# A change to a kernel

A Trainium2 kernel in Tile for eight cores. Each change is traced through the code before it is run; then its result is given, and at the end why.

## The inputs

From the reference program:

~~~python
kernel_name = 'mk_macaron_d1_jaxref_r8_3621d6'
_drawn_inputs = setup_float32
def setup_float32(seed: int=0):
    np.random.seed(seed)
    _w = jnp.asarray
    def _L0_attn_setup():
        import jax, jax.numpy as jnp
        import numpy as np
        B, N, DE, H, DH = (2, 128, 128, 16, 64)
        DK = H * DH
        MIN_EXP = -30.0
        EPS = 0.0001
        key = jax.random.key(0)
        ks = jax.random.split(key, 8)
        def g(i, shape, sc=1.0):
            return jax.random.normal(ks[i], shape, jnp.float32) * sc
        freqs = 10000.0 ** (-np.arange(DH // 2, dtype=np.float64) / (DH // 2))
        omega = jnp.asarray(np.tile(freqs[None, :], (H, 1)), jnp.float32)
        return {'x': g(0, (B, N, DE)), 'Wq': g(1, (DE, 2 * DK), 1.0 / np.sqrt(DE)), 'Wk': g(2, (DE, 2 * DK), 1.0 / np.sqrt(DE)), 'Wv': g(3, (DE, 2 * DK), 1.0 / np.sqrt(DE)), 'Wo': g(4, (2 * DK, DE), 1.0 / np.sqrt(2 * DK)), 'omega': omega, 'mu_raw': g(5, (H,)) - 2.0, 'sigma_raw': g(6, (H,)), 'eta_raw': jnp.ones((H,), jnp.float32), 'gamma_raw': jnp.ones((H,), jnp.float32), 'tau': jnp.ones((H,), jnp.float32), 'nu_raw': jnp.ones((H,), jnp.float32) * 4.0}
    _L0_attn_in = _L0_attn_setup()
    def _L0_ffn_setup():
        import jax, jax.numpy as jnp
        import numpy as np
        B, S, D = (4, 256, 128)
        E, K = (8, 2)
        H = 176
        key = jax.random.key(0)
        kx, kr, k1, k2, k3 = jax.random.split(key, 5)
        s = 0.02
        return {'x': jax.random.normal(kx, (B, S, D), dtype=jnp.float32), 'w_router': jax.random.normal(kr, (E, D), dtype=jnp.float32) * s, 'w1': jax.random.normal(k1, (E, D, H), dtype=jnp.float32) * s, 'w2': jax.random.normal(k2, (E, H, D), dtype=jnp.float32) * s, 'w3': jax.random.normal(k3, (E, D, H), dtype=jnp.float32) * s}
    _L0_ffn_in = _L0_ffn_setup()
    _d = {'L0_attn_x': _L0_attn_in['x'], 'L0_attn_Wq': _L0_attn_in['Wq'], 'L0_attn_Wk': _L0_attn_in['Wk'], 'L0_attn_Wv': _L0_attn_in['Wv'], 'L0_attn_Wo': _L0_attn_in['Wo'], 'L0_attn_omega': _L0_attn_in['omega'], 'L0_attn_mu_raw': _L0_attn_in['mu_raw'], 'L0_attn_sigma_raw': _L0_attn_in['sigma_raw'], 'L0_attn_eta_raw': _L0_attn_in['eta_raw'], 'L0_attn_gamma_raw': _L0_attn_in['gamma_raw'], 'L0_attn_tau': _L0_attn_in['tau'], 'L0_attn_nu_raw': _L0_attn_in['nu_raw'], 'L0_ffn_w_router': _L0_ffn_in['w_router'], 'L0_ffn_w1': _L0_ffn_in['w1'], 'L0_ffn_w2': _L0_ffn_in['w2'], 'L0_ffn_w3': _L0_ffn_in['w3']}
    _x0 = _d['L0_attn_x']
    _d['L0_attn_x'] = jax.random.normal(jax.random.fold_in(jax.random.key(0), 1), (8, 512, 128), dtype=_x0.dtype)
    del _x0
    return _d
def setup_float32(seed=0):
    import zlib
    import numpy as np
    out = dict(_drawn_inputs(seed))
    spreads = {'L0_attn_eta_raw': (1.0, 0.6),
     'L0_attn_gamma_raw': (1.0, 0.6),
     'L0_attn_tau': (1.0, 0.2),
     'L0_attn_nu_raw': (4.0, 0.6)}
    factors = {'L0_ffn_w_router': 8.0, 'L0_ffn_w1': 8.0, 'L0_ffn_w2': 8.0, 'L0_ffn_w3': 8.0}
    for name, (base, spread) in spreads.items():
        noise = np.random.default_rng([zlib.crc32(name.encode()), seed]).standard_normal(out[name].shape)
        drawn = base * np.exp(spread * noise) if base else spread * noise
        out[name] = jnp.asarray(drawn.astype(out[name].dtype))
    for name, factor in factors.items():
        out[name] = (out[name] * factor).astype(out[name].dtype)
    return out
def setup_inputs():
    return {k: jnp.asarray(v).astype(jnp.bfloat16) for k, v in setup_float32(0).items()}
~~~

## The kernel

This version passes the check below. Parts that the changes do not touch are left out, as marked.

~~~python
import math
import concourse.bass as bass
import concourse.tile as tile
from concourse import mybir
A = mybir.ActivationFunctionType
O = mybir.AluOpType
F32, BF, F32R, I32 = mybir.dt.float32, mybir.dt.bfloat16, mybir.dt.float32r, mybir.dt.int32
GROUPS = [list(range(8))]
C8 = ("core_a", "core_b", "hbm")
NG = 4
MAGIC = 12582912.0
TWO_PI = 2.0 * math.pi
PI_HI = 6.28125
PI_LO = TWO_PI - PI_HI
def input_shard_spec():
    spec = {"L0_attn_x": (None, C8, None), "L0_attn_omega": (C8, None)}
    for n in ("mu_raw", "sigma_raw", "eta_raw", "gamma_raw", "tau", "nu_raw"):
        spec["L0_attn_" + n] = (C8,)
    return spec
def kernel(tc, ins, outs):
    nc = tc.nc
    V, S, P, T = nc.vector, nc.scalar, nc.gpsimd, nc.tensor
# ... lines 23 to 25 left out
    EN = mybir.EngineType
    ACT, PE_, DVE_, POOL_ = EN.Activation, EN.PE, EN.DVE, EN.Pool
    with ExitStack() as es:
        es.enter_context(tc.manual_schedule(engines={ACT, PE_, DVE_, POOL_}))
        cst = es.enter_context(tc.tile_pool(name="cst", bufs=1))
        wk = es.enter_context(tc.tile_pool(name="wk", bufs=2))
        wk1 = es.enter_context(tc.tile_pool(name="wk1", bufs=1))
        wk3 = es.enter_context(tc.tile_pool(name="wk3", bufs=3))
        px = es.enter_context(tc.tile_pool(name="px", bufs=3, space=bass.MemoryType.PSUM))
        pt = es.enter_context(tc.tile_pool(name="pt", bufs=2, space=bass.MemoryType.PSUM))
        pm = es.enter_context(tc.tile_pool(name="pm", bufs=2, space=bass.MemoryType.PSUM))
        py = es.enter_context(tc.tile_pool(name="py", bufs=1, space=bass.MemoryType.PSUM))
        def mmt(shape, dtype=F32):
            return pm.tile(shape, dtype, name="mm", tag="mm")
        xb = cst.tile([128, NG, 128], BF, name="xb")
        w1 = cst.tile([128, 8, 176], BF, name="w1")
        w3 = cst.tile([128, 8, 176], BF, name="w3")
        w2 = cst.tile([128, 11, 128], BF, name="w2")
        prm = cst.tile([128, 6, 2], BF, name="prm")
        omrow = cst.tile([1, 2, 2, 32], BF, name="omrow")
        wr_b = cst.tile([8, 128], BF, name="wr_b")
        wq = cst.tile([128, 2, 128], BF, name="wq")
        wkk = cst.tile([128, 2, 128], BF, name="wkk")
        wv = cst.tile([128, 2, 128], BF, name="wv")
        wo = cst.tile([128, 2, 128], BF, name="wo")
# ... lines 51 to 53 left out
        def load_param(eng, k):
            eng.dma_start(out=prm[:, k, :], in_=ins["L0_attn_" + names[k]][:].unsqueeze(0).to_broadcast([128, 2]))
# ... lines 56 to 66 left out
        identf = cst.tile([128, 128], F32, name="identf")
        identb = cst.tile([128, 128], BF, name="identb")
# ... lines 69 to 71 left out
        P.affine_select(out=identf[:], in_=identf[:], pattern=[[-1, 128]], compare_op=O.not_equal, fill=1.0, base=0, channel_multiplier=1)
        for k in range(2, 5):
            load_param(nc.gpsimd, k)
        iot = wk.tile([128, 512], I32, name="iot", tag="L")
        sgn = cst.tile([128, 1], F32, name="sgn")
# ... lines 77 to 79 left out
        io = wk.tile([128, 2, 512], I32, name="io", tag="L")
        sel = cst.tile([128, 2, 2], BF, name="sel")
# ... lines 82 to 85 left out
        mhalf = cst.tile([128, 1], F32, name="mhalf")
        V.memset(mhalf[:], -0.5)
        halfpi = cst.tile([128, 1], F32, name="halfpi")
        V.memset(halfpi[:], math.pi / 2)
        onesb = cst.tile([128, 128], BF, name="onesb")
        V.memset(onesb[:], 1.0)
        cen = cst.tile([128, 128], BF, name="cen")
        V.tensor_copy(identb[:], identf[:])
        V.tensor_scalar(cen[:], identf[:], -1.0 / 128.0, None, O.add)
        AX = mybir.AxisListType.X
        def exp_tanh(ex, df):
            S.activation(ex, df, A.Tanh, scale=0.5)
        def exp_of_tanh(ex, tmp):
            V.tensor_scalar(tmp, ex, -1.0, 1.0, O.mult, O.add)
            V.reciprocal(tmp, tmp)
            V.scalar_tensor_tensor(out=ex, in0=ex, scalar=1.0, in1=tmp, op0=O.add, op1=O.mult)
        TSETS = ((0, 2), (2, 5), (5, 8), (8, 11))
        def ffn_experts(n, xTb, gt, wa, wb, finish, po, scl, on_act, idle=None):
            hg = wk.tile([128, 4, 1408], BF, name="f_hg", tag="DG")
            late1, late2 = [], []
            def tr(k, c):
                lo, hi = TSETS[c]
                ph = mmt([128, hi - lo, 128], BF)
                for j in range(lo, hi):
                    T.transpose(ph[:, j - lo, :], hg[:, k, 128 * j : 128 * j + 128], identb[:])
                hT = wk3.tile([128, 3, 128], BF, name="f_hT", bufs=5)
                if on_act(k, c):
                    S.copy(hT[:, 0 : hi - lo, :], ph[:])
                else:
                    V.tensor_copy(hT[:, 0 : hi - lo, :], ph[:])
                late2.append((k, c, hT))
            def w2mm(k, c, hT):
                lo, hi = TSETS[c]
                for j in range(lo, hi):
                    T.matmul(po[0][:, k, :], hT[:, j - lo, :], w2[:, j, :], start=(k == 0 and j == 0), stop=(k == n - 1 and j == 10), skip_group_check=True)
                if c == 3:
                    finish(k, po[0][:, k, :])
            def pgate(c, k):
                if idle and (c, k) == (2, 0):
                    idle()
                pg = pt.tile([128, 352], F32, name="pg", tag="pp")
                T.matmul(pg[:], xTb[:, k, :], wa[:, 2 * c : 2 * c + 2, :].rearrange("p e h -> p (e h)"))
                sg = wk3.tile([128, 352], F32, name="f_sg")
                S.activation(sg[:], pg[:], A.Silu, scale=scl[:, k : k + 1])
                return sg
            items = [(c, k) for k in range(n) for c in range(4)]
            nxt = pgate(*items[0])
            for i, (c, k) in enumerate(items):
                if True:
# ... lines 135 to 137 left out
                    pu = px.tile([128, 352], F32, name="pu", tag="xp")
# ... lines 139 to 164 left out
            yield
        def run(gen):
            for _ in gen:
                pass
        def exchange(dst, src, **pat):
            with tc.collective(replica_groups=GROUPS, shared_outs=[dst], sems=1) as cc:
                inc = cc.remote_dma_broadcast_einops(dst, src, remote_sem=cc.sems[0], **pat)
                cc.wait_inc(cc.sems[0], inc, acquire=[dst])
        dtf = cst.tile([128, 2, 512], F32, name="dtf")
        xTb1 = cst.tile([128, NG, 128], F32R, name="xTb1")
        gt1 = cst.tile([128, NG, 8], F32, name="gt1")
        x1 = cst.tile([128, NG, 128], F32, name="x1")
        wr_ = wk.tile([128, 2, 8, 176], F32R, name="w13r", tag="DG")
        CS = cst.tile([128, 2, 512], BF, name="CS")
        ang = wk1.tile([128, 512], F32, name="ang", tag="M1")
        rn = wk1.tile([128, 512], F32, name="rn", tag="M2")
        mv1 = cst.tile([128, 4, 2], F32, name="mv1")
        rs1 = cst.tile([128, 4], F32, name="rs1")
        st = wk.tile([128, 4, 6], F32, name="ln_st")
# ... lines 184 to 186 left out
        xTr = wk1.tile([128, NG, 128], BF, name="xTr", tag="SQ")
# ... lines 188 to 192 left out
        wrT_b = cst.tile([128, 8], BF, name="wrT_b")
        V.tensor_copy(wrT_b[:], ps[:])
        wrT = cst.tile([128, 8], F32, name="wrT")
        V.tensor_copy(wrT[:], ps[:])
        cenf = cst.tile([128, 128], F32, name="cenf")
        for g in range(NG):
            V.bn_aggr(out=mv1[:, g, :], in_=st[:, g, :])
        V.tensor_scalar(rs1[:], mv1[:, :, 1], 1e-5, None, O.add)
        P.tensor_tensor(out=rs1[:], in0=rs1[:], in1=mhalf[:].to_broadcast([128, 4]), op=O.pow)
        P.iota(iot[:], pattern=[[1, 512]], base=0, channel_multiplier=0)
        pc = px.tile([128, 512], F32, name="pc", tag="xp")
        T.matmul(pc[:], cen[:], xTr[:].rearrange("p g t -> p (g t)"))
        pl = pt.tile([128, NG + 1, 8], F32, name="pl", tag="pp")
        T.matmul(pl[:, NG, :], onesb[:], wrT_b[:])
        for g in range(NG):
            T.matmul(pl[:, g, :], xTr[:, g, :], wrT_b[:])
        warm = px.tile([128, 512], F32, name="warm", tag="xp")
        for _ in range(2):
            T.matmul(warm[:], identb[:], xTr[:].rearrange("p g t -> p (g t)"))
        em = cst.tile([128, 2], F32, name="em")
        ab = cst.tile([128, 4, 2], F32, name="ab")
        S.copy(xTb1[:].rearrange("p g t -> p (g t)"), pc[:])
        for c in range(4):
            P.tensor_copy(wr_[:, 1, 2 * c : 2 * c + 2], w3[:, 2 * c : 2 * c + 2])
        S.activation(em[:], prm[:, 0, :], A.Tanh, scale=0.5)
        S.copy(wr_[:, 0, 0:2], w1[:, 0:2])
        lg = wk.tile([128, 4, 8], F32, name="f_lg")
        top = wk.tile([128, 4, 8], F32, name="f_top")
        ex = wk.tile([128, 4, 8], F32, name="f_ex")
        df = wk.tile([128, 4, 8], F32, name="f_df")
        sm8 = wk.tile([128, 4, 8], F32, name="f_sm8")
        sm1 = wk.tile([128, 4], F32, name="f_sm")
        B8 = [128, 4, 8]
        V.tensor_tensor(out=lg[:], in0=mv1[:, :, 0:1].to_broadcast(B8), in1=pl[:, NG : NG + 1, :].to_broadcast(B8), op=O.mult)
        V.tensor_tensor(out=lg[:], in0=pl[:, 0:NG, :], in1=lg[:], op=O.subtract)
        for g in range(NG):
            V.max(top[:, g, :], lg[:, g, :])
        V.tensor_tensor(out=df[:], in0=lg[:], in1=top[:, :, 0:1].to_broadcast(B8), op=O.subtract)
        V.tensor_tensor(out=df[:], in0=df[:], in1=rs1[:].unsqueeze(2).to_broadcast(B8), op=O.mult)
        exp_tanh(ex[:], df[:])
        V.tensor_copy(wr_[:, 0, 2:4], w1[:, 2:4])
        V.tensor_tensor(out=gt1[:], in0=lg[:], in1=top[:, :, 1:2].to_broadcast(B8), op=O.is_ge)
        exp_of_tanh(ex[:], sm8[:])
        V.reduce_sum(out=sm1[:], in_=ex[:], axis=AX)
        V.tensor_tensor(out=gt1[:], in0=gt1[:], in1=ex[:], op=O.mult)
        V.reciprocal(sm1[:], sm1[:])
        V.scalar_tensor_tensor(out=sm1[:], in0=sm1[:], scalar=0.5, in1=rs1[:], op0=O.mult, op1=O.mult)
        V.tensor_tensor(out=gt1[:], in0=gt1[:], in1=sm1[:].unsqueeze(2).to_broadcast(B8), op=O.mult)
        V.tensor_copy(wr_[:, 0, 4:6], w1[:, 4:6])
        V.tensor_copy(wr_[:, 0, 6:8], w1[:, 6:8])
        om = cst.tile([128, 1], F32, name="om")
        P.iota(io[:, 0, :], pattern=[[-1, 512]], base=384, channel_multiplier=1)
        P.iota(io[:, 1, :], pattern=[[1, 512]], base=0, channel_multiplier=-1)
        P.tensor_copy(cenf[:], cen[:])
        wrTc = cst.tile([128, 8], F32, name="wrTc")
        mu = cst.tile([128, 2], F32, name="mu")
        nmu = cst.tile([128, 2], F32, name="nmu")
        sp = cst.tile([128, 4, 2], F32, name="sp")
        mask = cst.tile([128, 128], F32, name="mask")
        P.memset(mask[:], 0.0)
        P.affine_select(out=mask[:], in_=mask[:], pattern=[[-1, 128]], compare_op=O.is_ge, fill=-1e20, base=0, channel_multiplier=1)
        P.tensor_scalar(dtf[:], io[:], 0.0, None, O.max)
        def gathered(k):
            return (xT0[:, k] if k < 2 else xT1[:, k - 2]).rearrange("p r f -> p (r f)")
        xT0 = cst.tile([128, 2, 8, 64], BF, name="xT0")
        xT1 = cst.tile([128, 6, 8, 64], BF, name="xT1")
        st1 = cst.tile([128, 4, 6], F32, name="st1")
        mvs = cst.tile([128, 4, 2], F32, name="mvs")
        rss = cst.tile([128, 4], F32, name="rss")
        def share(g0, g1, dst):
            n = g1 - g0
            for k in range(g0, g1):
                V.bn_aggr(out=mvs[:, k, :], in_=st1[:, k, :])
            V.tensor_scalar(rss[:, g0:g1], mvs[:, g0:g1, 1], 1e-5, None, O.add)
            P.tensor_tensor(out=rss[:, g0:g1], in0=rss[:, g0:g1], in1=mhalf[:].to_broadcast([128, n]), op=O.pow)
            yield
            xn = wk.tile([128, 3, 128], BF, name="a_xn")
            for k in range(n):
                V.tensor_scalar(xn[:, k, :], x1[:, g0 + k, :], mvs[:, g0 + k, 0:1], rss[:, g0 + k : g0 + k + 1], O.subtract, O.mult)
            yield
            pT = mmt([128, n, 128], BF)
            for k in range(n):
                T.transpose(pT[:, k, :], xn[:, k, :], identb[:])
            yield
            mine = cst.tile([128, 2 * n, 64], BF, name=f"mine{g0}")
            V.tensor_copy(mine[:].rearrange("p b f -> p (b f)"), pT[:].rearrange("p n t -> p (n t)"))
            exchange(dst[:], mine[:], repeat="R p b f -> S p b R f")
        def finish1(k, po):
            V.tensor_tensor(out=x1[:, k, :], in0=po, in1=xb[:, k, :], op=O.add)
            V.bn_stats(out=st1[:, k, :], in_=x1[:, k, :])
        def warmup():
            for _ in range(2):
                T.matmul(warm[:], identb[:], xTr[:].rearrange("p g t -> p (g t)"))
        share0 = share(0, 1, xT0)
        share1 = share(1, 4, xT1)
        e1 = ffn_experts(NG, xTb1, gt1, wr_[:, 0], wr_[:, 1], finish1, [py.tile([128, 4, 128], F32, name="po", tag="yp")], rs1, lambda k, c: k < NG - 1 or c == 0, warmup)
        rmu = cst.tile([128, 2], F32, name="rmu")
        nA = cst.tile([128, 2], F32, name="nA")
        AB = cst.tile([128, 2], F32, name="AB")
        ncoef = cst.tile([128, 2], F32, name="ncoef")
        cz = cst.tile([128, 2], F32, name="cz")
        rc = cst.tile([128, 2], F32, name="rc")
        rc32 = cst.tile([128, 2], F32, name="rc32")
        nrc = cst.tile([128, 2], F32, name="nrc")
        chain = iter((
            lambda: V.tensor_scalar(mu[:], em[:], 0.5, 0.5 + 1e-4, O.mult, O.add),
            lambda: V.tensor_scalar(nmu[:], mu[:], -1.0, None, O.mult),
            lambda: V.reciprocal(rmu[:], mu[:]),
            lambda: V.tensor_scalar(rmu[:], rmu[:], -0.5, None, O.mult),
            lambda: V.tensor_scalar(sp[:], prm[:, 1:5, :], 0.0, None, O.max),
        ))
        def step1(n):
            for _ in range(n):
                next(e1)
                next(chain, lambda: None)()
        cls, tmp = {}, {}
        def tables_a(h, j):
            hs = slice(h, h + 1)
            if j == 0:
                cls[h] = wk.tile([128, 2, 512], F32, name="cl", tag=("RO", "cl")[h])
            P.tensor_scalar(cls[h][:, j, :], dtf[:, j, :], nmu[:, hs], -30.0, O.mult, O.max)
# ... lines 314 to 317 left out
        V.tensor_tensor(out=om[:], in0=pom[:], in1=sgn[:], op=O.mult)
# ... lines 319 to 323 left out
        V.scalar_tensor_tensor(out=ang[:], in0=rn[:], scalar=-PI_HI, in1=ang[:], op0=O.mult, op1=O.add)
# ... lines 325 to 327 left out
        V.scalar_tensor_tensor(out=ang[:], in0=rn[:], scalar=-PI_LO, in1=ang[:], op0=O.mult, op1=O.add)
# ... lines 329 to 339 left out
        M = cst.tile([128, 256], BF, name="M")
        wvT = cst.tile([128, 2, 128], BF, name="wvT")
# ... lines 342 to 361 left out
        EK = cst.tile([128, 2, 512], F32R, name="EK")
        EI = cst.tile([128, 2, 512], F32R, name="EI")
        RT = cst.tile([128, 2, 512], F32, name="RT")
        RA = cst.tile([128, 2, 512], F32, name="RA")
        TT = cst.tile([128, 2, 512], F32, name="TT")
        def tables_e(h):
            cl = cls[h]
            S.activation(EK[:, h, :], cl[:, 1, :], A.Exp)
            S.activation(EI[:, h, :], cl[:, 0, :], A.Exp, scale=-1.0)
        def tables_c(h):
            hs = slice(h, h + 1)
            cl = cls[h]
            e2 = wk.tile([128, 512], F32, name="e2", tag="G")
            S.activation(e2[:], cl[:, 0, :], A.Exp, scale=2.0)
            lv = wk.tile([128, 512], F32, name="lv")
            S.activation(lv[:], e2[:], A.Ln, scale=nA[:, hs], bias=AB[:, hs])
            tmp[h] = (e2, lv)
        def tables_s(h):
            e2, lv = tmp[h]
            P.tensor_tensor(out=e2[:], in0=cls[h][:, 0, :], in1=lv[:], op=O.subtract)
        def tables_b(h):
            hs = slice(h, h + 1)
            e2, lv = tmp[h]
            S.activation(RT[:, h, :], e2[:], A.Exp, bias=nlnu[:, hs])
            P.tensor_copy(RA[:, h, 0:128], RT[:, h, 384:512])
            P.tensor_copy(RA[:, h, 128:512], RT[:, h, 128:512])
        def tables_d(h):
            hs = slice(h, h + 1)
            e2, lv = tmp[h]
            V.tensor_scalar(TT[:, h, :], lv[:], rc32[:, hs], None, O.mult)
            V.scalar_tensor_tensor(out=TT[:, h, 384:512], in0=mask[:], scalar=nrc[:, hs], in1=TT[:, h, 384:512], op0=O.mult, op1=O.add)
        S.activation(ab[:], prm[:, 1:5, :], A.Abs)
        S.preload_act_table_set("natural_log_exp_and_others")
        nlnu = cst.tile([128, 2], F32, name="nlnu")
        OFF = [0, 1024, 128, 512]
        NU = 16
        B = {}
        U = {}
# ... lines 400 to 402 left out
        def proj(b, k):
            if k == 0:
                B[b] = Batch()
                B[b].QK = wk.tile([128, 2, 2, 512], BF, name="QK")
                B[b].p = [None] * 4
            xt = gathered(b)
            j, c = divmod(k, 2)
            B[b].p[k] = mmt([128, 512])
            T.matmul(B[b].p[k][:], (wq, wkk)[j][:, c, :], xt)
        def proj_e(b, k):
            j, c = divmod(k, 2)
            S.activation(B[b].QK[:, c, j, :], B[b].p[k][:], A.Copy, scale=(1.0, -2.0)[j])
        def vproj(b, half):
            if half == 0:
                B[b].Vp = wk3.tile([128, 4, 256], BF, name="Vp", bufs=4)
                B[b].pv = [None, None]
            xt = gathered(b)
            p1 = mmt([128, 512])
            for k in range(2):
                J = 2 * half + k
                T.matmul(p1[:, 256 * k : 256 * k + 256], xt[:, 128 * J : 128 * J + 128], M[:])
            B[b].pv[half] = p1
        def vproj_e(b, half):
            S.copy(B[b].Vp[:, 2 * half : 2 * half + 2, :].rearrange("p j m -> p (j m)"), B[b].pv[half][:])
        def squares(b, k):
            if k == 0:
                B[b].SQ = wk1.tile([128, 2, 2, 512], BF, name="SQ")
            j, c = divmod(k, 2)
            P.tensor_tensor(out=B[b].SQ[:, c, j, :], in0=B[b].QK[:, c, j, :], in1=B[b].QK[:, c, j, :], op=O.mult)
        def norms(b):
            B[b].pn = mmt([128, 2, 4, 2])
            for j in range(2):
                for I in range(4):
                    for c in range(2):
                        T.matmul(B[b].pn[:, j, I, :], B[b].SQ[:, c, j, 128 * I : 128 * I + 128], sel[:, j, :], start=(c == 0), stop=(c == 1))
        def norms_e(b):
            B[b].nrm = wk.tile([128, 2, 4, 2], F32, name="nrm")
            V.tensor_copy(B[b].nrm[:], B[b].pn[:])
        def diag(b, h, j, eng=P):
            if h == 0 and j == 0:
                B[b].DG = wk.tile([128, 2, 2, 4, 128], F32R, name="DG")
            eng.tensor_tensor(
                out=B[b].DG[:, h, j, :, :],
                in0=identf[:].unsqueeze(1).to_broadcast([128, 4, 128]),
                in1=B[b].nrm[:, j, :, h].unsqueeze(2).to_broadcast([128, 4, 128]),
                op=O.mult,
            )
        def rope_mul(b, k):
            m = wk1.tile([128, 2, 2, 512], BF, name=f"M{k + 1}")
            if k == 0:
                B[b].m = []
            B[b].m.append(m)
            V.tensor_tensor(out=m[:].rearrange(f4), in0=B[b].QK[:].rearrange(f4), in1=CS[:, k, :].unsqueeze(1).to_broadcast([128, 4, 512]), op=O.mult)
        def rope_add(b, k):
            if k == 0:
                B[b].RO = wk.tile([128, 2, 2, 512], BF, name="RO")
                V.tensor_tensor(out=B[b].RO[:, 0], in0=B[b].m[0][:, 0], in1=B[b].m[1][:, 1], op=O.subtract)
            else:
                V.tensor_tensor(out=B[b].RO[:, 1], in0=B[b].m[0][:, 1], in1=B[b].m[1][:, 0], op=O.add)
        ROWS = (((0, 2), 0), ((3,), 512), ((1,), 1024))
        def scores(u, between=None):
            b, h = divmod(u, 2)
            RO, DG = B[b].RO, B[b].DG
# ... lines 466 to 469 left out
            for rows, o0 in ROWS:
                bk = px.tile([128, 512], F32, name="xp", tag="xp")
# ... lines 472 to 490 left out
        def maha(u):
            L = U[u].L = wk.tile([128, 1280], F32, name="L")
            for bk, w, tab, o0 in U[u].bk:
                V.scalar_tensor_tensor(out=L[:, o0 : o0 + w], in0=bk[:, 0:w], scalar=0.0, in1=tab, op0=O.max, op1=O.mult)
        def logs(u):
            S.activation(U[u].L[:], U[u].L[:], A.Ln, bias=1.0)
        def logits(u):
            h = u % 2
            L = U[u].L
            U[u].mx = wk.tile([128, 4], F32, name="mx")
            for I in (3, 2, 1, 0):
                n = 128 * (I + 1)
                sl = slice(OFF[I], OFF[I] + n)
                V.tensor_tensor_reduce(out=L[:, sl], in0=L[:, sl], in1=TT[:, h, 512 - n : 512], scale=ncoef[:, h : h + 1], scalar=3.0e38, op0=O.add, op1=O.min, accum_out=U[u].mx[:, I : I + 1])
        def exps(u, rows):
            if rows[0] == 3:
                U[u].Pb = wk.tile([128, 1280], BF, name="Pb")
                U[u].sm = wk.tile([128, 4], F32, name="sm")
            for I in rows:
                n = 128 * (I + 1)
                sl = slice(OFF[I], OFF[I] + n)
                S.activation(U[u].Pb[:, sl], U[u].L[:, sl], A.Exp, bias=U[u].mx[:, I : I + 1], scale=-1.0, accum_out=U[u].sm[:, I : I + 1])
        def recip(u):
            V.reciprocal(U[u].sm[:], U[u].sm[:])
        def diag_r(u):
            U[u].DR = wk.tile([128, 4, 128], BF, name="DR")
            P.tensor_tensor(out=U[u].DR[:], in0=identf[:].unsqueeze(1).to_broadcast([128, 4, 128]), in1=U[u].sm[:].unsqueeze(2).to_broadcast([128, 4, 128]), op=O.mult)
        JS = ((0,), (1, 3), (2,))
        def ptrans(u, k):
            if k == 0:
                U[u].pp, U[u].PT = {}, {}
            pp = U[u].pp[k] = pt.tile([128, 512], F32, name="pp", tag="pp")
            w = 0
            for J in JS[k]:
                for I in range(J, 4):
                    T.matmul(pp[:, w : w + 128], U[u].Pb[:, OFF[I] + 128 * J : OFF[I] + 128 * J + 128], U[u].DR[:, I, :])
                    w += 128
        def ptrans_e(u, k):
            PT = U[u].PT[k] = wk3.tile([128, 512], BF, name="PT", bufs=4)
            w = sum(512 - 128 * J for J in JS[k])
            if k == 2:
                V.tensor_copy(PT[:, 0:w], U[u].pp[k][:, 0:w])
            else:
                S.copy(PT[:, 0:w], U[u].pp[k][:, 0:w])
        def values(u, k):
            b, h = divmod(u, 2)
            if h == 0 and k == 0:
                B[b].yp = py.tile([128, 512], F32, name="yp", tag="yp")
            w = 0
            for J in JS[k]:
                n = 512 - 128 * J
                T.matmul(B[b].yp[:, 128 * J : 512], B[b].Vp[:, J, 128 * h : 128 * h + 128], U[u].PT[k][:, w : w + n], start=(h == 0 and J == 0), stop=(h == 1 and J == 2), skip_group_check=True)
                w += n
        ysrc = {}
        yrcv = [cst.tile([128, 8, 2, 64], BF, name=f"yrcv{g}") for g in range(NG)]
        def y_out(b):
            g, bb = divmod(b, 2)
            if bb == 0:
                ysrc[g] = wk.tile([128, 2, 8, 64], BF, name="ysrc")
            V.tensor_copy(ysrc[g][:, bb, :, :].rearrange("p r f -> p (r f)"), B[b].yp[:])
            if bb == 1:
                exchange(yrcv[g][:], ysrc[g][:], rearrange="R p b S f -> S p R b f")
        x2 = cst.tile([128, NG, 128], F32, name="x2")
        xTb2 = cst.tile([128, NG, 128], BF, name="xTb2")
        gt2 = cst.tile([128, NG, 8], F32, name="gt2")
        ob = cst.tile([128, NG, 128], BF, name="ob")
        mv2 = cst.tile([128, NG, 2], F32, name="mv2")
        rs2 = cst.tile([128, NG], F32, name="rs2")
        xsum = {}
        def x2_sum(g):
            pr = xsum[g] = mmt([128, 128])
            for r in range(8):
                T.matmul(pr[:], yrcv[g][:, r].rearrange("p b f -> p (b f)"), identb[:], start=(r == 0), stop=(r == 7))
        def x2_add(g):
            V.tensor_tensor(out=x2[:, g, :], in0=xsum[g][:], in1=x1[:, g, :], op=O.add)
            st2 = wk.tile([128, 6], F32, name="st2")
            V.bn_stats(out=st2[:], in_=x2[:, g, :])
            V.bn_aggr(out=mv2[:, g, :], in_=st2[:])
        class Route:
            def __init__(self, g0, g1):
                self.gs, self.n = slice(g0, g1), g1 - g0
                self.g0 = g0
            def std(self):
                rs = rs2[:, self.gs]
                V.tensor_scalar(rs, mv2[:, self.gs, 1], 1e-5, None, O.add)
                P.tensor_tensor(out=rs, in0=rs, in1=mhalf[:].to_broadcast([128, self.n]), op=O.pow)
            def turn(self):
                n = self.n
                pT = self.pT = mmt([128, n, 128])
                for k in range(n):
                    T.transpose(pT[:, k, :], x2[:, self.g0 + k, :], identf[:])
            def turned(self, eng):
                n, pT = self.n, self.pT
                self.xTf = wk1.tile([128, 3, 128], F32, name="f_xTf")
                eng(self.xTf[:, 0:n, :], pT[:])
            def logit(self, eng):
                n = self.n
                pc = mmt([128, n, 128])
                self.pc = pc
                T.matmul(pc[:].rearrange("p g t -> p (g t)"), cenf[:], self.xTf[:, 0:n, :].rearrange("p g t -> p (g t)"))
                if eng is not None:
                    eng(xTb2[:, self.gs, :], pc[:])
                self.pl = mmt([128, n, 8])
                for k in range(n):
                    T.matmul(self.pl[:, k, :], self.xTf[:, k, :], wrTc[:])
            def gate1(self, tanh):
                n, pl, gt = self.n, self.pl, gt2[:, self.gs, :]
                top = wk.tile([128, 4, 8], F32, name="f_top")
                df = wk.tile([128, 4, 8], F32, name="f_df")[:, 0:n, :]
                self.ex = wk.tile([128, 4, 8], F32, name="f_ex")[:, 0:n, :]
                for k in range(n):
                    V.max(top[:, k, :], pl[:, k, :])
                V.tensor_tensor(out=df, in0=pl[:], in1=top[:, 0:n, 0:1].to_broadcast([128, n, 8]), op=O.subtract)
                V.tensor_tensor(out=df, in0=df, in1=rs2[:, self.gs].unsqueeze(2).to_broadcast([128, n, 8]), op=O.mult)
                self.tanh = tanh
                if tanh:
                    exp_tanh(self.ex, df)
                else:
                    S.activation(self.ex, df, A.Exp)
                V.tensor_tensor(out=gt, in0=pl[:], in1=top[:, 0:n, 1:2].to_broadcast([128, n, 8]), op=O.is_ge)
            def gate2(self):
                n, gt = self.n, gt2[:, self.gs, :]
                sm = wk.tile([128, 4], F32, name="f_sm")[:, 0:n]
                if self.tanh:
                    exp_of_tanh(self.ex, wk.tile([128, 4, 8], F32, name="f_sm8")[:, 0:n, :])
                V.reduce_sum(out=sm, in_=self.ex, axis=AX)
                V.tensor_tensor(out=gt, in0=gt, in1=self.ex, op=O.mult)
                V.reciprocal(sm, sm)
                V.scalar_tensor_tensor(out=sm, in0=sm, scalar=0.5, in1=rs2[:, self.gs], op0=O.mult, op1=O.mult)
                V.tensor_tensor(out=gt, in0=gt, in1=sm.unsqueeze(2).to_broadcast([128, n, 8]), op=O.mult)
        def finish2(g, po):
            V.tensor_tensor(out=ob[:, g, :], in0=po, in1=x2[:, g, :], op=O.add)
            og = cst.tile([128, 8, 128], BF, name=f"og{g}")
            exchange(og[:], ob[:, g, :], repeat="R p f -> S p R f")
            for bb in range(2):
                eng = nc.sync if g < NG - 1 or bb == 0 else nc.scalar
                eng.dma_start(out=out[2 * g + bb, :, :].rearrange("(r f) d -> f r d", f=64), in_=og[64 * bb : 64 * bb + 64, :, :])
        def filler(n):
            f = pt.tile([128, 512], F32, name="fill", tag="pp")
            for _ in range(n):
                T.matmul(f[:], identb[:], w1[:, 0:3, :].rearrange("p e h -> p (e h)")[:, 0:512])
        def squares_v(b, k):
            if k == 0 and b > 0:
                B[b].SQ = wk1.tile([128, 2, 2, 512], BF, name="SQ")
            j, c = divmod(k, 2)
            V.tensor_tensor(out=B[b].SQ[:, c, j, :], in0=B[b].QK[:, c, j, :], in1=B[b].QK[:, c, j, :], op=O.mult)
        B[0] = Batch()
        B[0].QK = wk.tile([128, 2, 2, 512], BF, name="QK")
        B[0].SQ = wk1.tile([128, 2, 2, 512], BF, name="SQ")
        B[0].p = [px.tile([128, 512], F32, name="p0", tag="xp") if k < 3 else pt.tile([128, 512], F32, name="p0", tag="pp") for k in range(4)]
        for k in range(4):
            T.matmul(B[0].p[k][:], (wq, wkk)[k // 2][:, k % 2, :], gathered(0))
        for k in range(4):
            proj_e(0, k)
        S.activation(ab[:], ab[:], A.Exp, scale=-1.0)
        S.activation(ab[:], ab[:], A.Ln, bias=1.0)
        P.tensor_tensor(out=sp[:], in0=sp[:], in1=ab[:], op=O.add)
        P.tensor_tensor(out=nA[:], in0=sp[:, 0, :], in1=rmu[:], op=O.mult)
        P.tensor_tensor(out=AB[:], in0=sp[:, 1, :], in1=sp[:, 2, :], op=O.add)
        P.tensor_tensor(out=AB[:], in0=AB[:], in1=nA[:], op=O.subtract)
        P.tensor_scalar(ncoef[:], sp[:, 3, :], 64.0, 0.5, O.add, O.mult)
        P.tensor_tensor(out=ncoef[:], in0=ncoef[:], in1=prm[:, 5, :], op=O.mult)
        P.tensor_scalar(cz[:], ncoef[:], 0.0, 1e-12, O.is_equal, O.mult)
        P.tensor_tensor(out=ncoef[:], in0=ncoef[:], in1=cz[:], op=O.add)
        for k in range(2, 4):
            S.activation(B[0].SQ[:, k % 2, 1, :], B[0].p[k][:], A.Square, scale=-2.0)
        m = B[0].m = [wk1.tile([128, 2, 2, 512], BF, name=f"M{t + 1}") for t in range(2)]
        def rope0(t, j):
            V.tensor_tensor(out=m[t][:, :, j, :], in0=B[0].QK[:, :, j, :], in1=CS[:, t, :].unsqueeze(1).to_broadcast([128, 2, 512]), op=O.mult)
# ... lines 660 to 690 left out
        def between0(i):
            if i == 0:
                next(share1)
            else:
                proj(1, 2)
                proj(1, 3)
# ... lines 697 to 714 left out
        def between1(i):
            if i == 0:
                norms(1)
            else:
                vproj(0, 0)
# ... lines 720 to 738 left out
        def between2(i):
            proj(2, 2 + i)
# ... lines 741 to 757 left out
        def between3(i):
            if i == 0:
                ptrans(0, 0)
                ptrans(0, 1)
            else:
                norms(2)
# ... lines 764 to 779 left out
        rope_add(2, 1)
        ptrans_e(0, 2)
        recip(1)
        diag_r(1)
# ... lines 784 to 792 left out
        vproj(3, 1)
        def act_copy(o, i):
            S.copy(o, i)
        def dve_copy(o, i):
            V.tensor_copy(o, i)
        r01, r2, r3 = Route(0, 2), Route(2, 3), Route(3, 4)
        for s in range(3, NU):
            even = s % 2 == 0
            qb = (s + 5) // 2 if not even and (s + 5) // 2 < 8 else None
            vb = s // 2 + 2 if even and s // 2 + 2 < 8 else None
            nb = (s + 3) // 2 if not even and (s + 3) // 2 < 8 else None
            db = (s + 1) // 2 if not even and (s + 1) // 2 < 8 else None
            eb = s // 2 + 1 if even and s // 2 + 1 < 8 else None
            new, mid, old = (s if 0 <= s < NU else None), (s - 1 if 1 <= s <= NU else None), (s - 2 if s >= 2 else None)
            if old is not None:
                ptrans(old, 0)
                ptrans_e(old, 0)
                ptrans(old, 1)
                ptrans_e(old, 1)
            if NU - 3 <= s < NU - 1:
                x2_sum(s - (NU - 3))
            if s == NU - 1:
                r01.turn()
            if not even and s // 2 + 2 < 8:
                vproj_e(s // 2 + 2, 1)
            if even and s // 2 + 2 < 8:
                proj_e(s // 2 + 2, 2)
            if new is not None and s > 0:
                maha(new)
            if even and s >= 4:
                y_out(s // 2 - 2)
            if eb is not None:
                diag(eb, 0, 0)
                diag(eb, 0, 1)
            if vb is not None:
                squares(vb, 0)
                squares(vb, 1)
            if nb is not None:
                squares(nb, 3)
            if db is not None:
                diag(db, 1, 0)
                diag(db, 1, 1)
            def late(i):
                if i == 0:
                    ptrans(s - 2, 2)
                    if nb is not None:
                        norms(nb)
            if new is not None and 0 < s < NU - 1:
                scores(s + 1, late)
            if mid is not None and mid > 0:
                logits(mid)
                exps(mid, (3, 2, 1, 0))
            if s == NU - 1:
                r01.turned(dve_copy)
            if NU - 3 <= s < NU - 1:
                x2_add(s - (NU - 3))
                if s == NU - 2:
                    r01.std()
            if s == NU - 1:
                ptrans(old, 2)
            if nb is not None:
                rope_mul(nb, 0)
                rope_mul(nb, 1)
            if eb is not None:
                rope_add(eb, 0)
                rope_add(eb, 1)
            if mid is not None:
                recip(mid)
                diag_r(mid)
            if vb is not None:
                squares(vb, 2)
            if old is not None:
                ptrans_e(old, 2)
            if new is not None and s > 0:
                logs(new)
            if nb is not None:
                norms_e(nb)
            if qb is not None:
                proj(qb, 0)
                proj_e(qb, 0)
                proj(qb, 1)
                proj_e(qb, 1)
            elif not even and s < NU:
                filler(2)
            if even and vb is None and s < NU:
                filler(2)
            if vb is not None:
                proj(vb, 3)
                proj_e(vb, 3)
                vproj(vb, 0)
                vproj_e(vb, 0)
            if old is not None:
                values(old, 0)
                values(old, 1)
                values(old, 2)
            if qb is not None:
                proj(qb, 2)
            if vb is not None:
                vproj(vb, 1)
        z = NU - 2
        y_out(6)
        ptrans(z, 0)
        ptrans_e(z, 0)
        ptrans(z, 1)
        ptrans_e(z, 1)
        r01.logit(None)
        logits(NU - 1)
        exps(NU - 1, (3, 2, 1, 0))
        dve_copy(xTb2[:, 0:2, :], r01.pc[:])
        r01.gate1(False)
        S.preload_act_table_set("silu_and_others")
        ptrans(z, 2)
        ptrans_e(z, 2)
        x2_sum(2)
        for k in range(3):
            values(z, k)
        z = NU - 1
        recip(z)
        U[z].DR = wk.tile([128, 4, 128], BF, name="DR")
        V.tensor_tensor(out=U[z].DR[:], in0=identf[:].unsqueeze(1).to_broadcast([128, 4, 128]), in1=U[z].sm[:].unsqueeze(2).to_broadcast([128, 4, 128]), op=O.mult)
        r01.gate2()
        x2_add(2)
        r2.std()
        ptrans(z, 0)
        ptrans_e(z, 0)
        ptrans(z, 1)
        PT = U[z].PT[1] = wk3.tile([128, 512], BF, name="PT", bufs=4)
        V.tensor_copy(PT[:], U[z].pp[1][:])
        r2.turn()
        r2.turned(dve_copy)
        ptrans(z, 2)
        PT = U[z].PT[2] = wk3.tile([128, 512], BF, name="PT", bufs=4)
        S.copy(PT[:, 0:256], U[z].pp[2][:, 0:256])
        for k in range(3):
            values(z, k)
        po2 = []
        e2 = ffn_experts(NG, xTb2, gt2, w1, w3, finish2, po2, rs2, lambda k, c: k < NG - 1 or c == 0)
        def advance(n):
            for _ in range(n):
                next(e2)
        y_out(7)
        po2.append(py.tile([128, 4, 128], F32, name="po", tag="yp"))
        advance(1)
        r2.logit(act_copy)
        advance(2)
        r2.gate1(True)
        advance(2)
        r2.gate2()
        advance(1)
        x2_sum(3)
        advance(1)
        x2_add(3)
        r3.std()
        advance(1)
        r3.turn()
        r3.turned(dve_copy)
        advance(1)
        r3.logit(act_copy)
        advance(1)
        r3.gate1(True)
        advance(1)
        r3.gate2()
        run(e2)
~~~

## The check

Each version is built for the chip and then run in the instruction-level simulator with its race detector on. The run must end, and the outputs must be finite and agree with the reference within bounds. A version can fail by a data race, a semaphore race, a deadlock, NaN or inf, wrong values, a read of memory that it has not written, or a refusal by the build. The simulator fills memory that was never written with NaN and refuses most reads of bytes that still belong to an earlier tile. Tile gives a tile its slot at its first write; tiles of one tag take their slots in the order in which the code first writes them, while other ready work may be reordered; a deadlock over slots is found when the kernel is built. The race detector takes semaphore waits and drains, with what follows from them, as order. Queue order serves between TensorE's matmuls and transposes, except in the row-tile case below; on another engine it does not order a compute instruction's write after an earlier compute instruction's read, whatever the distance. It also counts as data races, when nothing orders them, two engines on one PSUM bank and 32-partition quadrant, reads included; two matmuls from different row tiles of one tiling mode into one bank and quadrant; and two Pool instructions in which different Q7 cores both read or both write the same 16 partitions, the cores being counted from each operand's start partition. A wait on an engine's compute instruction covers its earlier compute instructions. Most reads of SBUF or PSUM bytes last written under another tensor's name are refused, padding included.

## Change 1, to the kernel above

~~~diff
--- before.py
+++ after.py
@@ -108,7 +108,7 @@
                 ph = mmt([128, hi - lo, 128], BF)
                 for j in range(lo, hi):
                     T.transpose(ph[:, j - lo, :], hg[:, k, 128 * j : 128 * j + 128], identb[:])
-                hT = wk3.tile([128, 3, 128], BF, name="f_hT", bufs=5)
+                hT = wk3.tile([128, 4, 128], BF, name="f_hT", bufs=5)
                 if on_act(k, c):
                     S.copy(hT[:, 0 : hi - lo, :], ph[:])
                 else:
@@ -221,7 +221,7 @@
         ex = wk.tile([128, 4, 8], F32, name="f_ex")
         df = wk.tile([128, 4, 8], F32, name="f_df")
         sm8 = wk.tile([128, 4, 8], F32, name="f_sm8")
-        sm1 = wk.tile([128, 4], F32, name="f_sm")
+        sm1 = cst.tile([128, 4], F32, name="sm1")
         B8 = [128, 4, 8]
         V.tensor_tensor(out=lg[:], in0=mv1[:, :, 0:1].to_broadcast(B8), in1=pl[:, NG : NG + 1, :].to_broadcast(B8), op=O.mult)
         V.tensor_tensor(out=lg[:], in0=pl[:, 0:NG, :], in1=lg[:], op=O.subtract)
@@ -233,11 +233,10 @@
         V.tensor_copy(wr_[:, 0, 2:4], w1[:, 2:4])
         V.tensor_tensor(out=gt1[:], in0=lg[:], in1=top[:, :, 1:2].to_broadcast(B8), op=O.is_ge)
         exp_of_tanh(ex[:], sm8[:])
+        V.tensor_tensor(out=gt1[:], in0=gt1[:], in1=ex[:], op=O.mult)
         V.reduce_sum(out=sm1[:], in_=ex[:], axis=AX)
-        V.tensor_tensor(out=gt1[:], in0=gt1[:], in1=ex[:], op=O.mult)
         V.reciprocal(sm1[:], sm1[:])
         V.scalar_tensor_tensor(out=sm1[:], in0=sm1[:], scalar=0.5, in1=rs1[:], op0=O.mult, op1=O.mult)
-        V.tensor_tensor(out=gt1[:], in0=gt1[:], in1=sm1[:].unsqueeze(2).to_broadcast(B8), op=O.mult)
         V.tensor_copy(wr_[:, 0, 4:6], w1[:, 4:6])
         V.tensor_copy(wr_[:, 0, 6:8], w1[:, 6:8])
         om = cst.tile([128, 1], F32, name="om")
@@ -278,7 +277,7 @@
             V.tensor_copy(mine[:].rearrange("p b f -> p (b f)"), pT[:].rearrange("p n t -> p (n t)"))
             exchange(dst[:], mine[:], repeat="R p b f -> S p b R f")
         def finish1(k, po):
-            V.tensor_tensor(out=x1[:, k, :], in0=po, in1=xb[:, k, :], op=O.add)
+            V.scalar_tensor_tensor(out=x1[:, k, :], in0=po, scalar=sm1[:, k : k + 1], in1=xb[:, k, :], op0=O.mult, op1=O.add)
             V.bn_stats(out=st1[:, k, :], in_=x1[:, k, :])
         def warmup():
             for _ in range(2):
@@ -556,6 +555,7 @@
         ob = cst.tile([128, NG, 128], BF, name="ob")
         mv2 = cst.tile([128, NG, 2], F32, name="mv2")
         rs2 = cst.tile([128, NG], F32, name="rs2")
+        sm2 = cst.tile([128, NG], F32, name="sm2")
         xsum = {}
         def x2_sum(g):
             pr = xsum[g] = mmt([128, 128])
@@ -610,16 +610,15 @@
                 V.tensor_tensor(out=gt, in0=pl[:], in1=top[:, 0:n, 1:2].to_broadcast([128, n, 8]), op=O.is_ge)
             def gate2(self):
                 n, gt = self.n, gt2[:, self.gs, :]
-                sm = wk.tile([128, 4], F32, name="f_sm")[:, 0:n]
+                sm = sm2[:, self.gs]
                 if self.tanh:
                     exp_of_tanh(self.ex, wk.tile([128, 4, 8], F32, name="f_sm8")[:, 0:n, :])
+                V.tensor_tensor(out=gt, in0=gt, in1=self.ex, op=O.mult)
                 V.reduce_sum(out=sm, in_=self.ex, axis=AX)
-                V.tensor_tensor(out=gt, in0=gt, in1=self.ex, op=O.mult)
                 V.reciprocal(sm, sm)
                 V.scalar_tensor_tensor(out=sm, in0=sm, scalar=0.5, in1=rs2[:, self.gs], op0=O.mult, op1=O.mult)
-                V.tensor_tensor(out=gt, in0=gt, in1=sm.unsqueeze(2).to_broadcast([128, n, 8]), op=O.mult)
         def finish2(g, po):
-            V.tensor_tensor(out=ob[:, g, :], in0=po, in1=x2[:, g, :], op=O.add)
+            V.scalar_tensor_tensor(out=ob[:, g, :], in0=po, scalar=sm2[:, g : g + 1], in1=x2[:, g, :], op0=O.mult, op1=O.add)
             og = cst.tile([128, 8, 128], BF, name=f"og{g}")
             exchange(og[:], ob[:, g, :], repeat="R p f -> S p R f")
             for bb in range(2):
@@ -795,7 +794,7 @@
             S.copy(o, i)
         def dve_copy(o, i):
             V.tensor_copy(o, i)
-        r01, r2, r3 = Route(0, 2), Route(2, 3), Route(3, 4)
+        r02, r3 = Route(0, 3), Route(3, 4)
         for s in range(3, NU):
             even = s % 2 == 0
             qb = (s + 5) // 2 if not even and (s + 5) // 2 < 8 else None
@@ -812,7 +811,7 @@
             if NU - 3 <= s < NU - 1:
                 x2_sum(s - (NU - 3))
             if s == NU - 1:
-                r01.turn()
+                x2_sum(2)
             if not even and s // 2 + 2 < 8:
                 vproj_e(s // 2 + 2, 1)
             if even and s // 2 + 2 < 8:
@@ -842,14 +841,13 @@
             if mid is not None and mid > 0:
                 logits(mid)
                 exps(mid, (3, 2, 1, 0))
-            if s == NU - 1:
-                r01.turned(dve_copy)
             if NU - 3 <= s < NU - 1:
                 x2_add(s - (NU - 3))
-                if s == NU - 2:
-                    r01.std()
             if s == NU - 1:
+                x2_add(2)
+                r02.std()
                 ptrans(old, 2)
+                r02.turn()
             if nb is not None:
                 rope_mul(nb, 0)
                 rope_mul(nb, 1)
@@ -863,6 +861,8 @@
                 squares(vb, 2)
             if old is not None:
                 ptrans_e(old, 2)
+            if s == NU - 1:
+                r02.turned(dve_copy)
             if new is not None and s > 0:
                 logs(new)
             if nb is not None:
@@ -889,67 +889,124 @@
                 proj(qb, 2)
             if vb is not None:
                 vproj(vb, 1)
+        WIDE = ((0, 512), (512, 1024), (1024, 1408))
+        items = [(k, c, WIDE[c], range(4 * c, min(4 * c + 4, 11))) for k in range(NG - 1) for c in range(3)]
+        items += [(NG - 1, c, (352 * c, 352 * c + 352), range(*TSETS[c])) for c in range(4)]
+        w1f = w1[:].rearrange("p e h -> p (e h)")
+        w3f = w3[:].rearrange("p e h -> p (e h)")
+        hg2 = wk.tile([128, NG, 1408], BF, name="f_hg", tag="DG")
+        sgs = [wk1.tile([128, 2, 512], F32, name="f_sg2", tag=t) for t in ("M1", "M2")]
+        pgs, hTs = {}, {}
+        def cuts(lo, hi):
+            return [(e, max(lo, 176 * e), min(hi, 176 * e + 176)) for e in range(8) if 176 * e < hi and 176 * e + 176 > lo]
+        def sgt(i):
+            return sgs[i // 2 % 2][:, i % 2, :]
+        def on_pool(i):
+            return items[i][0] < NG - 1 and items[i][1] < 2
+        def pgate(i):
+            if i >= len(items):
+                return
+            k, c, (lo, hi), js = items[i]
+            pgs[i] = px.tile([128, 512], F32, name="pg", tag="xp")
+            T.matmul(pgs[i][:, 0 : hi - lo], xTb2[:, k, :], w1f[:, lo:hi])
+        def silu(i):
+            if i >= len(items):
+                return
+            k, c, (lo, hi), js = items[i]
+            S.activation(sgt(i)[:, 0 : hi - lo], pgs[i][:, 0 : hi - lo], A.Silu, scale=rs2[:, k : k + 1])
+            if on_pool(i):
+                for e, a, b in cuts(lo, hi):
+                    sg = sgt(i)[:, a - lo : b - lo]
+                    P.tensor_tensor(out=sg, in0=sg, in1=gt2[:, k, e : e + 1].to_broadcast([128, b - a]), op=O.mult)
+        def up(i):
+            k, c, (lo, hi), js = items[i]
+            pu = pt.tile([128, 512], F32, name="pu", tag="pp")
+            T.matmul(pu[:, 0 : hi - lo], xTb2[:, k, :], w3f[:, lo:hi])
+            if on_pool(i):
+                V.tensor_tensor(out=hg2[:, k, lo:hi], in0=pu[:, 0 : hi - lo], in1=sgt(i)[:, 0 : hi - lo], op=O.mult)
+            else:
+                for e, a, b in cuts(lo, hi):
+                    V.scalar_tensor_tensor(out=hg2[:, k, a:b], in0=pu[:, a - lo : b - lo], scalar=gt2[:, k, e : e + 1], in1=sgt(i)[:, a - lo : b - lo], op0=O.mult, op1=O.mult)
+        def turn(i):
+            if not 0 <= i < len(items):
+                return
+            k, c, (lo, hi), js = items[i]
+            n = len(js)
+            ph = mmt([128, n, 128], BF)
+            for q, j in enumerate(js):
+                T.transpose(ph[:, q, :], hg2[:, k, 128 * j : 128 * j + 128], identb[:])
+            hTs[i] = wk3.tile([128, 4, 128], BF, name="f_hT", bufs=5)
+            (act_copy if c < 2 else dve_copy)(hTs[i][:, 0:n, :], ph[:])
+        def down(i):
+            if not 0 <= i < len(items):
+                return
+            k, c, (lo, hi), js = items[i]
+            for q, j in enumerate(js):
+                T.matmul(po2[:, k, :], hTs[i][:, q, :], w2[:, j, :], start=(i == 0 and q == 0), stop=(k == NG - 1 and j == 10), skip_group_check=True)
+            if j == 10:
+                finish2(k, po2[:, k, :])
+        def step2(i):
+            if i < len(items):
+                up(i)
+                pgate(i + 3)
+                silu(i + 3)
+            turn(i - 1)
+            down(i - 3)
         z = NU - 2
         y_out(6)
         ptrans(z, 0)
         ptrans_e(z, 0)
         ptrans(z, 1)
         ptrans_e(z, 1)
-        r01.logit(None)
+        r02.logit(None)
         logits(NU - 1)
         exps(NU - 1, (3, 2, 1, 0))
-        dve_copy(xTb2[:, 0:2, :], r01.pc[:])
-        r01.gate1(False)
+        dve_copy(xTb2[:, 0:3, :], r02.pc[:])
+        r02.gate1(False)
         S.preload_act_table_set("silu_and_others")
         ptrans(z, 2)
         ptrans_e(z, 2)
-        x2_sum(2)
         for k in range(3):
             values(z, k)
         z = NU - 1
         recip(z)
         U[z].DR = wk.tile([128, 4, 128], BF, name="DR")
         V.tensor_tensor(out=U[z].DR[:], in0=identf[:].unsqueeze(1).to_broadcast([128, 4, 128]), in1=U[z].sm[:].unsqueeze(2).to_broadcast([128, 4, 128]), op=O.mult)
-        r01.gate2()
-        x2_add(2)
-        r2.std()
-        ptrans(z, 0)
-        ptrans_e(z, 0)
-        ptrans(z, 1)
-        PT = U[z].PT[1] = wk3.tile([128, 512], BF, name="PT", bufs=4)
-        V.tensor_copy(PT[:], U[z].pp[1][:])
-        r2.turn()
-        r2.turned(dve_copy)
-        ptrans(z, 2)
-        PT = U[z].PT[2] = wk3.tile([128, 512], BF, name="PT", bufs=4)
-        S.copy(PT[:, 0:256], U[z].pp[2][:, 0:256])
+        r02.gate2()
+        for i in range(3):
+            pgate(i)
+        silu(0)
+        PT = U[z].PT = {k: wk3.tile([128, 512], BF, name="PT", bufs=4) for k in range(3)}
+        U[z].pp = {}
+        def ptrans15(k):
+            pp = U[z].pp[k] = pt.tile([128, 512], F32, name="pp", tag="pp")
+            w = 0
+            for J in JS[k]:
+                for I in range(J, 4):
+                    T.matmul(pp[:, w : w + 128], U[z].Pb[:, OFF[I] + 128 * J : OFF[I] + 128 * J + 128], U[z].DR[:, I, :])
+                    w += 128
+        ptrans15(0)
+        ptrans15(1)
+        dve_copy(PT[0][:], U[z].pp[0][:])
+        act_copy(PT[1][:], U[z].pp[1][:])
+        ptrans15(2)
+        dve_copy(PT[2][:, 0:256], U[z].pp[2][:, 0:256])
+        silu(1)
         for k in range(3):
             values(z, k)
-        po2 = []
-        e2 = ffn_experts(NG, xTb2, gt2, w1, w3, finish2, po2, rs2, lambda k, c: k < NG - 1 or c == 0)
-        def advance(n):
-            for _ in range(n):
-                next(e2)
-        y_out(7)
-        po2.append(py.tile([128, 4, 128], F32, name="po", tag="yp"))
-        advance(1)
-        r2.logit(act_copy)
-        advance(2)
-        r2.gate1(True)
-        advance(2)
-        r2.gate2()
-        advance(1)
-        x2_sum(3)
-        advance(1)
-        x2_add(3)
-        r3.std()
-        advance(1)
-        r3.turn()
-        r3.turned(dve_copy)
-        advance(1)
-        r3.logit(act_copy)
-        advance(1)
-        r3.gate1(True)
-        advance(1)
-        r3.gate2()
-        run(e2)
+        yh = ysrc[3][:, 1, :, :].rearrange("p r f -> p (r f)")
+        act_copy(yh[:, 0:256], B[7].yp[:, 0:256])
+        dve_copy(yh[:, 256:512], B[7].yp[:, 256:512])
+        exchange(yrcv[3][:], ysrc[3][:], rearrange="R p b S f -> S p R b f")
+        po2 = py.tile([128, 4, 128], F32, name="po", tag="yp")
+        silu(2)
+        N2 = len(items)
+        route3 = {
+            6: lambda: (x2_sum(3), x2_add(3), r3.std()),
+            7: lambda: (r3.turn(), r3.turned(dve_copy), r3.logit(act_copy), r3.gate1(True)),
+            8: lambda: r3.gate2(),
+        }
+        for i in range(N2 + 3):
+            if i in route3:
+                route3[i]()
+            step2(i)
~~~

### Trace

1. Hunks, in order.
 - `f_hT` in `ffn_experts` grows from `[128, 3, 128]` to `[128, 4, 128]` BF, 5 slots: 256 B × 5 = 1280 B more per partition.
 - `sm1` moves from wk tag `f_sm` to cst, `[128, 4]`.
 - The layer-1 gate drops its final multiply by `sm1`, and the mask multiply moves above `reduce_sum`.
 - `finish1` becomes `scalar_tensor_tensor` with `scalar=sm1[:, k : k + 1]`.
 - `sm2` `[128, NG]` is added. `gate2` writes it and `finish2` reads it.
 - Routes become `r02` (groups 0 to 2) and `r3`. At `s == 15`, `x2_sum(2)`, `x2_add(2)`, `r02.std()`, `turn` and `turned` replace the `r01` calls.
 - The tail has its own expert pipeline: `items`, `pgate`, `silu`, `up`, `turn`, `down`, `step2`. It uses tags `xp`, `pp`, `mm`, `yp`, `DG`, `M1`, `M2`, `f_hT`, and places route 3 at trips 6, 7 and 8.
 - `ptrans15` and a split `y_out(7)` are added.

2. Gate scale moved past the down projection. Does it commute? In `T.matmul(po2[:, k, :], hTs[i][:, q, :], w2[:, j, :], ...)` the stationary operand is `[h, token]`, so tokens are on the output's partitions. A per-token factor is then a `[P, 1]` scalar. `sm1` still gets reduce, reciprocal and `0.5 * rs1` before e1 is created. The new operands of `finish1` are one PSUM tensor, one SBUF tensor and a pointer scalar; the PSUM page of the Trainium skill allows VectorE one PSUM tensor input and does not count pointer scalars. How `ffn_experts` applies `gt` is partly left out; its parameter is still passed as `gt1`. The algebra holds on the printed lines.

3. `x2_sum(2)` at s = 15. Does its data exist? At s = 14 `y_out(14 // 2 - 2)` is `y_out(5)`: g = 2, bb = 1, so `exchange(yrcv[2][:], ...)` is issued there with its wait. `x2_sum(2)` comes one trip later. `r02.std()` reads `mv2[:, 0:3, 1]`, written by `x2_add(0)` at s = 13, `x2_add(1)` at s = 14 and `x2_add(2)` just above. Supplied in full.

4. Slots of `mm` (2). `xsum[2]` is released by `x2_add(2)`; `pT` of three groups is 3 × 128 × 4 = 1536 B, within one 2 KiB bank, and is released by `turned`. Then `pc` and `pl` take the two slots, read by `dve_copy(xTb2[:, 0:3, :], r02.pc[:])` and by `gate1`. The next taker is `turn(0)` in trip 1. No cycle there.

5. Slots of `xp` (3) and `pp` (2). `pgate(0..2)` take three `xp` tiles; the earlier holders, from scores(15), were read by `maha(15)` at s = 15. In trip i, `pgate(i + 3)` needs the bank of item i, whose reader `silu(i)` was issued earlier (0, 1, 2 ahead of the loop). `ptrans15(0)` and `(1)` hold both `pp` slots, and both copies precede `ptrans15(2)`. These advance.

6. `yp` (1). `y_out(6)` reads B[6].yp before `values(14, 0)` writes B[7].yp. The two halves of `yh` are read by ACT and DVE from one bank; the language has Tile serialize same-bank pairs of two engines within a tensor. `po2` is first written by `down(0)` in trip 3, after both copies.

7. SBUF reuse. `f_sg2` is 2 × 512 × 4 = 4096 B, as is a rope `M1` tile (2 × 2 × 512 × 2). Slot rotation: `silu(i + 3)` writes quarter (i + 3) mod 4, last read by `up(i - 1)` one trip earlier. `hg2` is 11264 B, like `wr_`. The Pool multiplies in `silu` act in place on disjoint column ranges, all from partition 0, so each core stays on its own partitions.

8. What does each item index mean? The first list has 3 groups × 3 pieces = items 0 to 8, all with k < 3. The second adds items 9 to 12 with k = NG - 1 = 3. So `len(items)` is 13.
 - Trip 0: `up(0)`, `pgate(3)` = (k 1, c 0), reading `xTb2[:, 1, :]`, written by the three-group copy.
 - Trip 5: `pgate(8)` = (k 2, c 2), also covered.
 - Trip 6: `route3[6]` does `x2_sum(3), x2_add(3), r3.std()`. Then `step2(6)` calls `up(6)` and `pgate(9)`, item (3, 0).

9. Who writes `xTb2[:, 3, :]` before that? The printed writers of `xTb2` are `dve_copy(xTb2[:, 0:3, :], r02.pc[:])` and, in `logit`, `eng(xTb2[:, self.gs, :], pc[:])`. For r3 the latter runs in `route3[7]` through `r3.logit(act_copy)`, called ahead of `step2(7)`. `step2(6)` is a trip earlier. So `T.matmul(pgs[i][:, 0 : hi - lo], xTb2[:, k, :], w1f[:, lo:hi])` with i = 9, k = 3 takes its stationary operand from 128 columns that nothing has yet written.

10. Could scheduling repair it? TensorE is among the `manual_schedule` engines, and dependencies follow trace order: a read traced before a write gives the write a wait on the read, never the reverse. `xTb2` is made by a single `cst.tile` call, so no earlier generation supplies the bytes. The `pgate` guard `if i >= len(items)` is 9 >= 13, false. `silu(9)` has its scale, since `rs2[:, 3:4]` comes from `r3.std()` in trip 6, yet its PSUM input is already tainted. The old tail ran `r3.logit` inside `advance` steps; the three-item lookahead here outruns route 3 by one trip.

11. Remaining places. `up(9)` comes in trip 9 and finds `gt2[:, 3]`, made by `r3.gate2()` at trip 8, and the `xTb2` written at trip 7. `down(9)` is in trip 12, and the last, `down(12)`, in trip 15 = N2 + 2. Only the lookahead read is early.

12. Weighing. The read at item 9 happens on every schedule, ahead of any output. No slot cycle or illegal operand turned up on the printed lines. NaN would follow from the same bytes, but the unwritten read is met first. The forecast is a failure on a read of unwritten `xTb2[:, 3, :]`.

Verdict before the run: it reads memory that it has not written, or goes out of bounds (chance of passing: 3 in 100).

### Result

The version read memory that it had not written, or went out of bounds.

~~~text
concourse.bass_interp.WorkerFailure: Worker process crashed during simulation: 1 (exit code 1), 2 (exit code 1), 3 (exit code 1), 5 (exit code 1), 6 (exit code 1), 7 (exit code 1)
Worker 1 raised RuntimeError: Attempt to read data for sbuf tensor xTb2_593 (id: 116) accessed memory that's uninitialized
(The other workers' errors are in this exception's `raised`, and on stderr.)
~~~

## Trying a fix

Steps 8 to 10 already find it: the uninitialized sbuf tensor `xTb2_593` of Worker 1's message is `xTb2`, whose `xTb2[:, 3, :]` is read by `pgate(9)` in trip 6, ahead of `r3.logit(act_copy)` in trip 7. A repair must write group 3 before `step2(6)`; moving both earlier route stages keeps the lookahead.

~~~diff
--- before.py
+++ after.py
@@ -1003,6 +1003,6 @@
         N2 = len(items)
         route3 = {
-            6: lambda: (x2_sum(3), x2_add(3), r3.std()),
-            7: lambda: (r3.turn(), r3.turned(dve_copy), r3.logit(act_copy), r3.gate1(True)),
+            5: lambda: (x2_sum(3), x2_add(3), r3.std()),
+            6: lambda: (r3.turn(), r3.turned(dve_copy), r3.logit(act_copy), r3.gate1(True)),
             8: lambda: r3.gate2(),
         }
~~~

`route3[6]` runs before `step2(6)`, so `pgate(9)` gets a written `xTb2[:, 3, :]`. The sum moves to trip 5, after `exchange(yrcv[3][:], ...)`, and `r3.gate2()` stays at trip 8, ahead of `up(9)`. Each of the two `mm` slots is read before its next taker, and no space is added. The remaining risk is a race or wrong value in the new tail that the stopped run never reached; that seems the smaller likelihood. Chance of passing: 85 in 100.

The patched version passed the check.

The pass confirms that the two moved route stages suffice: group 3 of `xTb2` is written ahead of `step2(6)`, a cure of the order; it was not run on a chip. "A repair must write group 3 before `step2(6)`" is too strong: issuing `pgate(9)` after the write would also do. Given up is one trip of work traced between the last exchange and `x2_sum(3)`, behind whose wait for `yrcv[3]` TensorE's later matmuls queue.

## Why change 1 failed

The rule is the language's, not the chip's: a read traced ahead of its only write receives no wait on it. Before the change the gate lookahead in `ffn_experts` was the single `nxt` item, and nine `advance` steps stood ahead of `r3.logit`. With four pieces per group, group 3 starts at item 12, so its operand was likely written in time; the loop body is partly left out. A chip would be harmed (not run): the matmul would multiply whatever bytes SBUF held, and group 3's first gate piece would be wrong.

The trace in hindsight. Steps 8 to 10 decided it, and they hold. Also right are step 7's "last read by `up(i - 1)` one trip earlier" and step 5's "the bank of item i, whose reader `silu(i)`", with 3 slots. Two sentences are false, and neither bears on the forecast. Step 12's "ahead of any output": `down(2)` runs in trip 5, reaches `j == 10` and calls `finish2(0, ...)`, so group 0's exchange and `dma_start` are traced before trip 6. Step 6's "halves of `yh` are read": ACT and DVE read the halves of `B[7].yp` and write those of `yh`. Step 2 rested on the left-out body of `ffn_experts` for how `gt` is applied. The patched version's pass bears out, in the simulator, the commuted scale, the slots of `mm`, `pp`, `xp` and `yp`, and the split copy into `ysrc[3]`.

To carry over. When a hand-written software pipeline prefetches a fixed number of items ahead, find the first item of each late-produced group and check that its prefetch trip, not its use trip, follows the write of its operand.
